# A change to a kernel

A Trainium2 kernel in raw Bass. Each change is traced through the code before it is run; then its result is given, and at the end why.

## The inputs

From the reference program:

~~~python
kernel_name = 'mk_gps_d2_gnn_r32_f79c3d'
~~~

The reference program's inputs, by name, type and shape:

~~~text
x: float32 [625, 256]
src: int32 [20000]
dst: int32 [20000]
L0_gnn_W: float32 [4, 256, 64]
L0_gnn_a_src: float32 [4, 64]
L0_gnn_a_dst: float32 [4, 64]
L0_mix_kln_weight: float32 [8, 1, 32]
L0_mix_kln_bias: float32 [8, 1, 32]
L0_mix_vln_weight: float32 [8, 1, 32]
L0_mix_vln_bias: float32 [8, 1, 32]
L0_ffn_Wr: float32 [256, 8]
L0_ffn_br: float32 [8]
L0_ffn_W1: float32 [8, 256, 256]
L0_ffn_b1: float32 [8, 256]
L0_ffn_g1: float32 [8, 256]
L0_ffn_be1: float32 [8, 256]
L0_ffn_m1: float32 [8, 256]
L0_ffn_v1: float32 [8, 256]
L0_ffn_W2: float32 [8, 256, 256]
L0_ffn_b2: float32 [8, 256]
L0_ffn_g2: float32 [8, 256]
L0_ffn_be2: float32 [8, 256]
L0_ffn_m2: float32 [8, 256]
L0_ffn_v2: float32 [8, 256]
L0_ffn_Wo: float32 [8, 256, 256]
L0_ffn_bo: float32 [8, 256]
L1_gnn_W1: float32 [256, 512]
L1_gnn_b1: float32 [512]
L1_gnn_W2: float32 [512, 512]
L1_gnn_b2: float32 [512]
L1_gnn_W3: float32 [512, 512]
L1_gnn_b3: float32 [512]
L1_gnn_Wfc: float32 [512, 256]
L1_gnn_bfc: float32 [256]
L1_mix_Wq: float32 [256, 8, 256]
L1_mix_bq: float32 [8, 256]
L1_mix_Wk: float32 [256, 8, 256]
L1_mix_bk: float32 [8, 256]
L1_mix_Wv: float32 [256, 8, 256]
L1_mix_bv: float32 [8, 256]
L1_mix_Wo: float32 [8, 256, 256]
L1_mix_bo: float32 [256]
L1_mix_proj: float32 [256, 256]
L1_mix_W1: float32 [256, 256]
L1_mix_bias1: float32 [256]
L1_mix_W2: float32 [256, 256]
L1_mix_bias2: float32 [256]
L1_mix_g1: float32 [256]
L1_mix_beta1: float32 [256]
L1_mix_g2: float32 [256]
L1_mix_beta2: float32 [256]
L1_ffn_router_w1: float32 [256, 128]
L1_ffn_router_b1: float32 [128]
L1_ffn_router_w2: float32 [128, 6]
L1_ffn_router_b2: float32 [6]
L1_ffn_expert_w1: float32 [6, 256, 256]
L1_ffn_expert_b1: float32 [6, 256]
L1_ffn_expert_w2: float32 [6, 256, 256]
L1_ffn_expert_b2: float32 [6, 256]
L1_ffn_expert_w3: float32 [6, 256, 256]
L1_ffn_expert_b3: float32 [6, 256]
~~~

## The kernel

This version passes the check below. Parts that the changes do not touch are left out, as marked.

~~~python
from contextlib import ExitStack
import numpy as np
import concourse.bass as bass
from concourse import mybir
F32 = mybir.dt.float32
F16 = mybir.dt.float16
F32R = mybir.dt.float32r
BF16 = mybir.dt.bfloat16
I32 = mybir.dt.int32
ALU = mybir.AluOpType
ACT = mybir.ActivationFunctionType
AX = mybir.AxisListType
N = 625
R = 125
T = N // R
# ... lines 16 to 18 left out
NF = 628
# ... lines 20 to 23 left out
BANK = 512
LO = 313
HI = N - LO
FIELD = 12
GROUP = 32
GROUPS = CHUNKS // GROUP
UNROLL = 10
SCALAR_HOT = (1, 4, 7)
BODIES, PER_BODY = (GROUP - 2) // UNROLL, len(SCALAR_HOT)
assert GROUP * EP < 2 ** FIELD and (GROUP - 2) % UNROLL == 0 and GROUPS * GROUP == CHUNKS
PASSES = ((0, 0), (1, 0), (0, 1))
GH, GO = 4, 64
# ... lines 36 to 40 left out
class Own:
    def __init__(self, eng, sem):
        self.eng, self.sem, self.count = eng, sem, 0
    def add(self, instruction):
        self.count += 1
        instruction.then_inc(self.sem, 1)
    def settle(self):
        self.eng.wait_ge(self.sem, self.count)
class Scope:
# ... lines 50 to 57 left out
    def sem(self, name):
        return self.nc.alloc_semaphore(f"{self.part}_{name}")
# ... lines 60 to 65 left out
def rest(engine, parts, whole, at=()):
# ... lines 67 to 69 left out
def product(pe, nc, outs, blocks, left, right, left_low=(), right_low=(), more=False):
    for n, (i, j) in enumerate(PASSES):
# ... lines 72 to 75 left out
        for k in range(blocks):
            for to, at in outs:
                mm = nc.tensor.matmul(to, left(i, k), right(j, k)[:, at], start=n == 0 and k == 0,
# ... lines 79 to 102 left out
def count_edges_and_mix(nc, inp, g):
    with ExitStack() as ctx:
        a = Scope(nc, ctx, "count")
# ... lines 106 to 109 left out
        node_no = a.sb("node_no", [EP, N + 1], F16)
        away = a.sb("away", [EP, len(SCALAR_HOT), LO + 1], F16)
        hot_dst = a.sb("hot_dst", [EP, GROUP, N + 1], BF16)
        hot_src = a.sb("hot_src", [EP, GROUP, LO + 1], BF16)
        packed = a.sb("packed", [R, 2, T, LO], I32)
        total = a.sb("total", [R, T, N], I32)
        total_lo, total_hi = total[:, :, 0:LO], total[:, :, LO:N]
# ... lines 117 to 128 left out
        x_in, edges_in, gat_in, mix_in = (a.sem(n) for n in ("x_in", "edges_in", "gat_in", "mix_in"))
        consts, zeros = a.sem("consts"), a.sem("zeros")
        earlier_counts = a.sem("earlier_counts")
        hot, src_hot, away_ready, split_edges, hot_used, counted, unloaded, decoded, summed = (
            a.sem(n) for n in ("hot", "src_hot", "away_ready", "split_edges", "hot_used", "counted", "unloaded", "decoded", "summed"))
        vec = a.sem("vec")
        xn_ready, xt_mm, xt_ready, h_mm, h_ready = (a.sem(n) for n in ("xn_ready", "xt_mm", "xt_ready", "h_mm", "h_ready"))
        dev_ready, sq_ready, kv_in, kv_ready, kv_mm, kv_block, out_mm, base = (
            a.sem(n) for n in ("dev_ready", "sq_ready", "kv_in", "kv_ready", "kv_mm", "kv_block", "out_mm", "base"))
        dn_ready, pool = a.sem("dn_ready"), a.sem("pool")
# ... lines 139 to 151 left out
        def _(pool_eng):
            own = Own(pool_eng, pool)
            nc.gpsimd.iota(node_no[:], [[1, N + 1]], base=0, channel_multiplier=0,
                           allow_small_or_imprecise_dtypes=True).then_inc(consts, 1)
            nc.gpsimd.memset(g.ones[:], 1.0).then_inc(consts, 1)
            pool_eng.wait_ge(consts, 2)
            nc.gpsimd.affine_select(out=g.ident[:], in_=g.ones[:], compare_op=ALU.is_equal, fill=0.0, base=0,
                                    pattern=[[-1, P]], channel_multiplier=1).then_inc(consts, 1)
            nc.gpsimd.memset(kv[:], 0.0).then_inc(zeros, 1)
            nc.gpsimd.memset(g.xT[:, :, N:NF], 0.0).then_inc(zeros, 1)
            nc.gpsimd.memset(g.edges[:, :, N:NF], 0.0).then_inc(zeros, 1)
            nc.gpsimd.memset(g.edgesT[:, :, N:NF], 0.0).then_inc(zeros, 1)
            nc.gpsimd.memset(g.h[:, :, :, GO:GO + 1], 1.0).then_inc(zeros, 1)
            def add_counts(n):
                pool_eng.wait_ge(decoded, n + 1)
                if n >= 2:
                    pool_eng.wait_ge(summed, n - 1)
# ... lines 169 to 173 left out
            pool_eng.wait_ge(xn_ready, T)
            nc.gpsimd.tensor_tensor(g.x1[:], g.x[:], g.xn[:], ALU.add).then_inc(base, 1)
            pool_eng.wait_ge(sq_ready, 1)
# ... lines 177 to 181 left out
            pool_eng.wait_ge(dn_ready, 1)
            pool_eng.wait_ge(mix_in, 64)
            flat = dev[:].rearrange("p t h o -> p t (h o)")
            for wt, bias, to in ((ln_w[0], ln_w[1], key), (ln_w[2], ln_w[3], val)):
                own.add(nc.gpsimd.tensor_tensor(to[:], flat, wt[:].unsqueeze(1).to_broadcast([R, T, D]), ALU.mult))
            own.settle()
            for wt, bias, to in ((ln_w[0], ln_w[1], key), (ln_w[2], ln_w[3], val)):
                nc.gpsimd.tensor_tensor(to[:], to[:], bias[:].unsqueeze(1).to_broadcast([R, T, D]), ALU.add).then_inc(kv_in, 1)
# ... lines 190 to 192 left out
        def _(dve):
            own = Own(dve, vec)
# ... lines 195 to 205 left out
            def one_hots(group, i, last=False, src=True):
                if group and last:
                    dve.wait_ge(counted, T * group)
                elif group:
                    dve.wait_ge(hot_used, i + ((GROUP - 1) * (group - 1) + 1))
                c = i + GROUP * group
# ... lines 212 to 216 left out
                ins.then_inc(hot, 1)
            def one_hot_group(group):
                one_hots(group, 0)
                with dve.Fori(0, (GROUP - 2) // UNROLL) as i:
                    for j in range(UNROLL):
                        one_hots(group, i * UNROLL + (j + 1), src=j not in SCALAR_HOT)
                one_hots(group, GROUP - 1, last=True)
            def decode(group):
                dve.wait_ge(unloaded, T * (group + 1))
                if group >= 2:
                    dve.wait_ge(summed, group - 1)
                to_low, to_high = (low[:], high[:, :, 0:HI]) if group else (total_lo, total_hi)
                nc.vector.tensor_single_scalar(to_low, packed[:, group % 2], 2 ** FIELD - 1, ALU.bitwise_and)
                nc.vector.tensor_single_scalar(to_high, packed[:, group % 2, :, 0:HI], FIELD, ALU.logical_shift_right).then_inc(decoded, 1)
# ... lines 231 to 254 left out
            for av, to in ((av_src, g.score_src), (av_dst, g.score_dst)):
                own.add(nc.vector.tensor_tensor(prod[:], g.h[:, :, :, 0:GO], av[:].unsqueeze(1).to_broadcast([R, T, GH, GO]), ALU.mult))
                own.settle()
                own.add(nc.vector.tensor_reduce(to[:], prod[:], AX.X, ALU.add))
# ... lines 259 to 270 left out
            nc.vector.tensor_tensor(g.edges[:, :, 0:LO], g.edges[:, :, 0:LO], low[:], ALU.add)
            nc.vector.tensor_tensor(g.edges[:, :, LO:N], g.edges[:, :, LO:N], high[:, :, 0:HI], ALU.add)
        @block.scalar
        def _(act):
            def source_hots(group):
                with act.Fori(0, BODIES) as body:
                    before = body * PER_BODY + group * BODIES * PER_BODY
                    act.wait_ge(src_hot, before + 1)
                    for n, j in enumerate(SCALAR_HOT):
                        c = body * UNROLL + (j + 1 + GROUP * group)
                        nc.scalar.activation(away[:, n], node_no[:, 0:LO + 1], ACT.Abs, bias=neg_column[:, bass.ds(c, 1)]).then_inc(away_ready, 1)
                    for n, j in enumerate(SCALAR_HOT):
                        i = body * UNROLL + (j + 1)
                        c = i + GROUP * group
                        if group:
                            act.wait_ge(hot_used, i + ((GROUP - 1) * (group - 1) + 1))
                        act.wait_ge(away_ready, before + (n + 1))
                        nc.scalar.activation(hot_src[:, bass.ds(i, 1), :].rearrange("p a n -> p (a n)"), away[:, n], ACT.Relu,
                                             bias=field[:, bass.ds(c, 1)], scale=neg_field[:, bass.ds(c, 1)]).then_inc(src_hot, 1)
            def unload(group):
                for t in range(T):
                    act.wait_ge(counted, T * group + t + 1)
                    if group >= 2:
                        act.wait_ge(decoded, group - 1)
                    nc.scalar.copy(packed[:, group % 2, t], cnt[t][0:R, 0:LO]).then_inc(unloaded, 1)
            act.wait_ge(consts, 1)
            act.wait_ge(split_edges, 1)
            nc.scalar.mul(neg_column[:], column[:], -1.0)
            nc.scalar.mul(neg_field[:], field[:], -1.0).then_inc(src_hot, 1)
            source_hots(0)
            source_hots(1)
            unload(0)
            source_hots(2)
            unload(1)
            act.wait_ge(xt_mm, 1)
            nc.scalar.copy(g.xT[:, 0, 0:4 * R], aux[0][:, 0:4 * R])
            nc.scalar.copy(g.xT[:, 1, 0:4 * R], aux[2][:, 0:4 * R])
            nc.scalar.copy(g.xT[:, :, 4 * R:N], aux[1][:, 0:2 * R].rearrange("p (k n) -> p k n", k=KB)).then_inc(xt_ready, 1)
            act.wait_ge(zeros, 5)
            for i in range(3):
                n = min(2, T - 2 * i)
                act.wait_ge(h_mm, min(2 * i + 2, T))
                nc.scalar.copy(g.h[:, 2 * i:2 * i + n, :, 0:GO],
                               aux[i][0:R, 0:n * D].rearrange("p (t h o) -> p t h o", t=n, h=GH)).then_inc(h_ready, 1)
            source_hots(3)
            unload(2)
            source_hots(4)
            unload(3)
            act.wait_ge(kv_mm, 2)
            act.wait_ge(zeros, 1)
            for k in range(KB):
                for b in range(P // MO):
                    q = slice(b * MO, (b + 1) * MO)
                    last = nc.scalar.mul(kv[q, k, q], aux[k][q, q], 1.0 / N)
            last.then_inc(kv_block, 1)
            act.wait_ge(summed, GROUPS - 2)
            nc.scalar.copy(g.edges[:, :, 0:N], total[:]).then_inc(earlier_counts, 1)
            unload(4)
        @block.tensor
        def _(pe):
            def count(group, i, first=False, last=False):
                for t in range(T):
                    if first and group:
                        pe.wait_ge(unloaded, T * (group - 1) + t + 1)
                    mm = nc.tensor.matmul(cnt[t][0:R, 0:LO], hot_dst[:, bass.ds(i, 1), t * R:(t + 1) * R].rearrange("p a n -> p (a n)"),
                                          hot_src[:, bass.ds(i, 1), 0:LO].rearrange("p a n -> p (a n)"), start=first, stop=last)
                    if last:
                        mm.then_inc(counted, 1)
                if not last:
                    mm.then_inc(hot_used, 1)
# ... lines 341 to 351 stand in the diff
            count_group(1)
            pe.wait_ge(xn_ready, T)
            pe.wait_ge(consts, 3)
            for t in range(T):
                for k in range(KB):
                    bank, at = (aux[2 * k], t * R) if t < 4 else (aux[1], k * R)
                    mm = nc.tensor.transpose(bank[:, at:at + R], g.xn[:, t, k * P:(k + 1) * P], g.ident[0:R, 0:R])
            mm.then_inc(xt_mm, 1)
            pe.wait_ge(xt_ready, 1)
            pe.wait_ge(gat_in, 64)
            for t in range(T):
                for k in range(KB):
                    mm = nc.tensor.matmul(aux[t // 2][0:R, (t % 2) * D:(t % 2 + 1) * D], g.xT[:, k, t * R:(t + 1) * R],
                                          w_gat[:, k].rearrange("p h o -> p (h o)"), start=k == 0, stop=k == KB - 1)
                mm.then_inc(h_mm, 1)
            count_group(2)
            count_group(3)
            pe.wait_ge(kv_in, 2)
            pe.wait_ge(h_ready, 3)
            for k in range(KB):
                for t in range(T):
                    mm = nc.tensor.matmul(aux[k][:, 0:P], key[:, t, k * P:(k + 1) * P], val[:, t, k * P:(k + 1) * P],
                                          start=t == 0, stop=t == T - 1)
                mm.then_inc(kv_mm, 1)
            pe.wait_ge(kv_block, 1)
            for t in range(T):
                for k in range(KB):
                    at = (t % 2) * D + k * P
                    mm = nc.tensor.matmul(aux[t // 2][0:R, at:at + P], g.xT[:, k, t * R:(t + 1) * R], kv[:, k], start=True, stop=True)
                mm.then_inc(out_mm, 1)
            count_group(4)
def attend(nc, inp, g):
    with ExitStack() as ctx:
        a = Scope(nc, ctx, "gat")
        mask = a.sb("mask", [R, T, NF])
        diag = a.sb("diag", [R, 3, NF])
        junk = a.sb("junk", [R, 2, NF])
        top = a.sb("top", [R, T, GH])
        above, below, src_leak = a.sb("above", [R, T, GH]), a.sb("below", [R, T, GH]), a.sb("src_leak", [R, T, GH])
        e_pos, e_neg = a.sb("e_pos", [R, 2, T, NF]), a.sb("e_neg", [R, 2, T, NF])
        sumsT = a.sb("sumsT", [GO + 1, NF])
        den = a.sb("den", [R, 2, T])
        agg = a.sb("agg", [R, 2, T, GO])
        par = a.sb("par", [E0, 2, len(BATCH_NORM), D])
        exponent = a.sb("exponent", [P, 2, KB * E0])
        slot = [a.ps(f"slot{i}", [P, 2, BANK]) for i in range(3)]
        out = a.ps("agg_ps", [P, 2, BANK])
        SRC, ABOVE, BELOW = range(3)
# ... lines 400 to 408 stand in the diff
            for layer in range(2):
                for i, name in enumerate(BATCH_NORM):
                    sp.dma_start(par[:, layer, i], inp[f"L0_ffn_{name}{layer + 1}"]).then_inc(par_in, 16)
        @block.gpsimd
        def _(pool_eng):
            own = Own(pool_eng, pool)
# ... lines 415 to 421 stand in the diff
                    pool_eng.wait_ge(row_mm, n - 2)
                score = (g.score_src, above, below)[kind]
# ... lines 424 to 429 stand in the diff
            own.add(nc.gpsimd.tensor_single_scalar(var, var, 1e-3, ALU.add))
            own.add(nc.gpsimd.tensor_tensor(bias, bias, mean, ALU.subtract))
            own.settle()
            own.add(nc.gpsimd.tensor_tensor(var, var, exponent[:], ALU.pow))
            own.settle()
            own.add(nc.gpsimd.tensor_tensor(scale, scale, var, ALU.mult))
            own.settle()
            own.add(nc.gpsimd.tensor_tensor(bias, bias, scale, ALU.mult))
            own.settle()
            nc.gpsimd.tensor_tensor(bias, bias, shift, ALU.add)
            pool_eng.wait_ge(degrees, T)
            nc.gpsimd.tensor_single_scalar(g.deg[:], g.deg[:], 1.0, ALU.add).then_inc(degrees, 1)
            pool_eng.wait_ge(degrees, T + 1)
# ... lines 443 to 462 stand in the diff
                    mm = nc.tensor.matmul(slot[kind][0:R, c, 0:CH], g.ones[0:R, 0:R], diag[:, n % 3, c * CH:(c + 1) * CH],
                                          start=True, stop=True)
                mm.then_inc(row_mm, 1)
            def aggregate(h):
                if h:
                    pe.wait_ge(agg_used, h)
                for s in range(T):
                    pe.wait_ge(weights, T * h + s + 1)
                    for c in range(2):
                        mm = nc.tensor.matmul(out[0:GO + 1, c, 0:CH], g.h[:, s, h, :], e_pos[:, h % 2, s, c * CH:(c + 1) * CH],
                                              start=s == 0, stop=s == T - 1)
                mm.then_inc(agg_mm, 1)
            def turn_back(h):
                pe.wait_ge(sums_copied, h + 1)
                for t in range(T):
# ... lines 478 to 484 stand in the diff
                for i in range(len(BATCH_NORM)):
                    for k in range(KB):
                        at = ((layer * len(BATCH_NORM) + i) * KB + k) * E0
                        mm = nc.tensor.transpose(out[:, 0, at:at + E0], par[:, layer, i, k * P:(k + 1) * P], g.ident[0:E0, 0:E0])
            mm.then_inc(par_mm, 1)
            for kind, h in ORDER[4:7]:
                row(kind, h)
            pe.wait_ge(par_ready, 1)
            aggregate(0)
            for kind, h in ORDER[7:10]:
                row(kind, h)
            turn_back(0)
            aggregate(1)
            for kind, h in ORDER[10:]:
                row(kind, h)
            turn_back(1)
            aggregate(2)
            turn_back(2)
            aggregate(3)
            turn_back(3)
        @block.scalar
# ... lines 506 to 513 stand in the diff
                for kind, e, score, done in ((ABOVE, e_pos, g.score_src, above_used), (BELOW, e_neg, src_leak, below_used)):
                    act.wait_ge(row_mm, ORDER.index((kind, h)) + 1)
                    for s in range(T):
                        nc.scalar.activation(halves(e[:, h % 2, s]), slot[kind][0:R, :, 0:CH], ACT.Exp,
                                             bias=score[:, s, h:h + 1]).then_inc(done, 1)
            def copy_sums(h):
                act.wait_ge(agg_mm, h + 1)
                nc.scalar.copy(halves(sumsT[:]), out[0:GO + 1, :, 0:CH]).then_inc(sums_copied, 1)
            act.wait_ge(leaked, 1)
            exponentials(0)
            act.wait_ge(par_mm, 1)
            nc.scalar.copy(g.affine[:].rearrange("p l i e -> p (l i e)"), out[:, 0, 0:2 * len(BATCH_NORM) * KB * E0]).then_inc(par_ready, 1)
            exponentials(1)
            copy_sums(0)
            exponentials(2)
            copy_sums(1)
            exponentials(3)
            copy_sums(2)
            copy_sums(3)
        @block.vector
        def _(dve):
            own = Own(dve, vec)
            own.add(nc.vector.tensor_scalar(mask[:], g.edges[:], 0.0, NONE, ALU.is_equal, ALU.mult))
            own.settle()
            def levels(h):
                dve.wait_ge(row_mm, ORDER.index((SRC, h)) + 1)
                for t in range(T):
                    n = T * h + t
                    if n >= 2:
                        dve.wait_ge(maxed, n - 1)
                    nc.vector.tensor_tensor_reduce(halves(junk[:, n % 2]), halves(mask[:, t]), slot[SRC][0:R, :, 0:CH],
                                                   1.0, NONE, ALU.add, ALU.max, top[:, t, h:h + 1]).then_inc(maxed, 1)
                dve.wait_ge(maxed, T * (h + 1))
                best, score = top[:, :, h], g.score_dst[:, :, h]
                own.add(nc.vector.scalar_tensor_tensor(best, best, 0.1 * NONE, best, ALU.is_gt, ALU.mult))
                own.settle()
                own.add(nc.vector.tensor_tensor(best, best, score, ALU.add))
                own.settle()
                own.add(nc.vector.scalar_tensor_tensor(best, best, LEAK, best, ALU.mult, ALU.max))
                own.settle()
                nc.vector.tensor_tensor(above[:, :, h], score, best, ALU.subtract)
                nc.vector.scalar_tensor_tensor(below[:, :, h], score, LEAK, best, ALU.mult, ALU.subtract).then_inc(level_ready, 1)
            def weigh(h):
                dve.wait_ge(copied, T)
                for s in range(T):
# ... lines 559 to 566 stand in the diff
                b = h % 2
                sums = out[0:R, 0, 0:T * (GO + 1)].rearrange("p (t o) -> p t o", t=T)
                own.add(nc.vector.tensor_single_scalar(den[:, b], sums[:, :, GO], 1e-9, ALU.max))
                own.settle()
                own.add(nc.vector.reciprocal(den[:, b], den[:, b]))
                own.settle()
                nc.vector.tensor_tensor(agg[:, b], sums[:, :, 0:GO], den[:, b].unsqueeze(2).to_broadcast([R, T, GO]), ALU.mult).then_inc(agg_used, 1)
                dve.wait_ge(agg_used, h + 1)
                to = g.x1[:, :, h * GO:(h + 1) * GO]
                own.add(nc.vector.scalar_tensor_tensor(to, agg[:, b], 0.0, to, ALU.max, ALU.add))
            levels(0)
            levels(1)
            weigh(0)
            levels(2)
            weigh(1)
            finish(0)
            levels(3)
            weigh(2)
            finish(1)
            weigh(3)
            finish(2)
            for s in range(T):
                nc.vector.tensor_reduce(g.deg[:, s:s + 1], g.edgesT[:, s], AX.X, ALU.add).then_inc(degrees, 1)
            finish(3)
class Shared:
    def __init__(self, a):
        self.ident, self.ones = a.sb("ident", [P, P]), a.sb("ones", [P, P])
        self.xn, self.x1 = a.sb("xn", [R, T, D]), a.sb("x1", [R, T, D])
        self.xT = a.sb("xT", [P, KB, NF])
        self.edges = a.sb("edges", [R, T, NF])
        self.deg = a.sb("deg", [R, T])
        self.affine = a.sb("affine", [P, 2, len(BATCH_NORM), KB * E0])
        self.stats, self.mv = a.sb("stats", [R, T, 6]), a.sb("mv", [R, T, 2])
        self.rstd, self.minus_half = a.sb("rstd", [R, T]), a.sb("minus_half", [R, T])
        self.var_ready, self.rstd_ready = a.sem("var_ready"), a.sem("rstd_ready")
def share_attention(g, a):
    g.x = a.sb("x", [R, T, D])
    g.edgesT = a.sb("edgesT", [R, T, NF])
    g.h = a.sb("h", [R, T, GH, GO + 1])
    g.score_src, g.score_dst = a.sb("score_src", [R, T, GH]), a.sb("score_dst", [R, T, GH])
def share_layer1(g, a):
    g.xn_parts = a.parts("xn", [R, T, D])
    g.adj = a.parts("adj", [R, T, NF])
    g.att = a.sb("att", [R, T, D])
def run_experts(nc, inp, g, layer, nth):
    pre = f"L{layer}_ffn_"
    top2 = layer == 1
    names = ("expert_w1", "expert_w2", "expert_w3") if top2 else ("W1", "W2", "Wo")
    W = [inp[pre + n] for n in names]
    E = W[0].shape[0]
    PAIRS = E // 2
    BANKS = (T + 1) // 2
    with ExitStack() as ctx:
        a = Scope(nc, ctx, f"ffn{layer}")
        raw = [[a.sb(f"raw{s}_{m}", [P, KB, D]) for m in range(3)] for s in range(2)]
        w = [[a.parts(f"w{s}_{m}", [P, KB, D]) for m in range(3)] for s in range(2)]
# ... lines 623 to 633 left out
        gateT = a.sb("gateT", [E, N])
# ... lines 635 to 641 left out
        par_in, gate_in, w_in = a.sem("par_in"), a.sem("gate_in"), [a.sem(f"w_in{s}") for s in range(2)]
        xn_ready, xt_mm, xt_ready, xt_hi = (a.sem(n) for n in ("xn_ready", "xt_mm", "xt_ready", "xt_hi"))
        order_ready, par_mm, par_ready, rh_mm, rh_ready = (
            a.sem(n) for n in ("order_ready", "par_mm", "par_ready", "rh_mm", "rh_ready"))
        logit_mm, shifted, exped, gt_mm, gt_ready = (
            a.sem(n) for n in ("logit_mm", "shifted", "exped", "gt_mm", "gt_ready"))
        fm_done, fm_free, rt_done, rt_free = (a.sem(n) for n in ("fm_done", "fm_free", "rt_done", "rt_free"))
        w_hi, w_lo, hid_hi, hid_lo, xt_lo, pads = (a.sem(n) for n in ("w_hi", "w_lo", "hid_hi", "hid_lo", "xt_lo", "pads"))
        vec, pool = a.sem("vec"), a.sem("pool")
        block = ctx.enter_context(nc.Block())
        @block.sync
        def _(sp):
# ... lines 654 to 657 left out
            if top2:
                for m in range(2):
                    sp.dma_start(par[:, m], inp[pre + f"expert_b{m + 1}"]).then_inc(par_in, 16)
# ... lines 661 to 670 left out
            with sp.Fori(0, PAIRS - 1) as i:
# ... lines 672 to 677 left out
        def _(pool_eng):
            own = Own(pool_eng, pool)
            for part in range(2):
                nc.gpsimd.memset(xT_parts[part][:, :, N:NF].bitcast(F32), 0.0).then_inc(pads, 1)
            deviation(nc, own, g, nth, 1e-5)
            for m in range(3):
                pool_eng.wait_ge(w_hi, m + 1)
                rest(nc.gpsimd, w[0][m], raw[0][m]).then_inc(w_lo, 1)
            for k in range(KB):
                pool_eng.wait_ge(xt_lo, k + 1)
# ... lines 688 to 691 left out
            def split_weights(e, s):
                for m in range(3):
                    pool_eng.wait_ge(w_hi, e * 3 + (m + 1))
                    rest(nc.gpsimd, w[s][m], raw[s][m]).then_inc(w_lo, 1)
            split_weights(1, 1)
            with pool_eng.Fori(0, PAIRS - 1) as i:
# ... lines 698 to 700 left out
        def _(dve):
            own = Own(dve, vec)
            normalize(nc, own, g, nth, g.x1, g.xn, xn_ready)
            for k in range(KB):
                dve.wait_ge(xt_hi, k + 1)
                for c, at in ((0, slice(0, 4 * R)), (1, slice(4 * R, N))):
# ... lines 707 to 781 left out
            def expert(e, s, more=True, last=False):
# ... lines 783 to 789 left out
                if last:
                    for b in range(BANKS):
# ... lines 792 to 794 left out
                        to = g.x1[:, 2 * b:2 * b + n]
                        nc.vector.tensor_tensor(to, to, rt[b][0:R, 0:n * D].rearrange("p (t d) -> p t d", t=n), ALU.add).then_inc(rt_free, 1)
# ... lines 797 to 799 left out
            with dve.Fori(0, PAIRS - 1) as i:
# ... lines 801 to 805 left out
        def _(act):
            if top2:
                act.wait_ge(par_mm, 1)
                nc.scalar.copy(par_col[:].rearrange("p m e -> p (m e)"), rt[0][:, 0:2 * KB * E]).then_inc(par_ready, 1)
            act.wait_ge(w_in[0], 48)
            for m in range(3):
                nc.scalar.copy(w[0][m][0][:], raw[0][m][:]).then_inc(w_hi, 1)
            for k in range(KB):
                act.wait_ge(xt_mm, k + 1)
                nc.scalar.copy(xT_parts[0][:, k, 0:4 * R], fm[k][:, 0, 0:4 * R])
                nc.scalar.copy(xT_parts[0][:, k, 4 * R:N], fm[k][:, 1, 0:R]).then_inc(xt_hi, 1)
            if top2:
                act.wait_ge(par_ready, 1)
            def unload(e, m):
                for k in range(KB):
# ... lines 821 to 823 left out
                    for to, done in ((hid_parts[m][0], hid_hi), (hid[m], fm_free)):
                        nc.scalar.activation(halves(to[:, k]), fm[k][:, :, 0:CH], ACT.Relu,
# ... lines 826 to 838 left out
            with act.Fori(0, E - 2) as e:
# ... lines 840 to 842 left out
            nc.scalar.copy(gateT[:, 0:4 * R], aux[0:E, 0:4 * R]).then_inc(gt_ready, 1)
# ... lines 844 to 846 left out
            nc.scalar.copy(gateT[:, 4 * R:N], aux[0:E, 0:R]).then_inc(gt_ready, 1)
            unload(E - 1, 1)
        @block.tensor
        def _(pe):
            if top2:
                pe.wait_ge(par_in, 32)
                for m in range(2):
                    for k in range(KB):
                        at = (m * KB + k) * E
                        mm = nc.tensor.transpose(rt[0][:, at:at + E], par[:, m, k * P:(k + 1) * P], g.ident[0:E, 0:E])
                mm.then_inc(par_mm, 1)
            for k in range(KB):
                for t in range(T):
                    pe.wait_ge(xn_ready, t + 1)
                    mm = nc.tensor.transpose(fm[k][:, t // 4, t % 4 * R:(t % 4 + 1) * R], g.xn[:, t, k * P:(k + 1) * P], g.ident[0:R, 0:R])
                mm.then_inc(xt_mm, 1)
            def hidden(e, m, s, first=False):
                src, src_lo = (xT_parts, xt_lo) if m == 0 else (hid_parts[0], hid_lo)
                for f in range(KB):
# ... lines 866 to 870 left out
                    for n, (i, j) in enumerate(PASSES):
                        if f == 0 and n == 0:
                            pe.wait_ge(w_hi, e * 3 + (m + 1))
                        elif f == 0 and i:
                            pe.wait_ge(w_lo, e * 3 + (m + 1))
                        for k in range(KB):
                            if f == 0 and m == 1 and n == 0:
                                pe.wait_ge(hid_hi, e * 4 + (k + 1))
                            elif f == 0 and j:
# ... lines 880 to 900 left out
            if top2:
                pe.wait_ge(par_ready, 1)
# ... lines 903 to 921 left out
            with pe.Fori(0, PAIRS - 1) as i:
                pair(i * 2)
            for t in range(4):
                mm = nc.tensor.transpose(aux[0:E, t * R:(t + 1) * R], gate[:, t], g.ident[0:R, 0:R])
# ... lines 926 to 930 left out
            nc.tensor.transpose(aux[0:E, 0:R], gate[:, 4], g.ident[0:R, 0:R]).then_inc(gt_mm, 1)
# ... lines 932 to 940 left out
def run_heads(nc, inp, g, nth):
# ... lines 942 to 949 left out
    with ExitStack() as ctx:
# ... lines 951 to 975 left out
        proj_in, bias_in, w_in = a.sem("proj_in"), a.sem("bias_in"), [a.sem(f"w_in{m}") for m in range(4)]
        w_hi, w_lo = [a.sem(f"w_hi{m}") for m in range(4)], [a.sem(f"w_lo{m}") for m in range(4)]
        (xn_ready, xt_mm, xt_hi, xt_lo, consts, proj_mm, proj_hi, proj_lo, hb_mm, hb_ready, fm_done, fm_free, squared, qk_lo,
         summed, aux_done, sqk_ready, uk_done, uk_exp, pk_ready, pq_ready, px_done, px_hi, px_lo, kvt_done,
         kvt_whole, kvt_hi, kvt_lo, z_ready, z_bias_ready, q_sum_ready, kvo_done, kvo_hi, kvo_lo, out_done, out_free, rec_ready, vec, pool, diag_ready, dinv_mm,
         loops_added, adj_ready, adj_hi) = (a.sem(n) for n in (
# ... lines 982 to 984 left out
             "kvo_lo", "out_done", "out_free", "rec_ready", "vec", "pool", "diag_ready", "dinv_mm", "loops_added", "adj_ready", "adj_hi"))
        block = ctx.enter_context(nc.Block())
        @block.sync
        def _(sp):
# ... lines 989 to 1002 left out
            with sp.Fori(0, H - 1) as h:
# ... lines 1004 to 1007 left out
        def _(pool_eng):
            own = Own(pool_eng, pool)
            nc.gpsimd.memset(dinv_diag[:, N:NF], 0.0).then_inc(consts, 1)
# ... lines 1011 to 1013 left out
            for part in range(2):
                nc.gpsimd.memset(xT[part][:, :, N:NF].bitcast(F32), 0.0).then_inc(consts, 1)
                nc.gpsimd.memset(kvo[part][:, :, D + 1:ROW].bitcast(F32), 0.0).then_inc(consts, 1)
            for t in range(T):
                at = slice(t * R, (t + 1) * R)
                nc.gpsimd.tensor_tensor(g.edges[:, t, at], g.edges[:, t, at], g.ident[0:R, 0:R], ALU.add).then_inc(loops_added, 1)
            deviation(nc, own, g, nth, 1e-5)
            def weights_low(h, m):
                pool_eng.wait_ge(w_hi[m], h + 1)
                rest(nc.gpsimd, wgt[m], raw[m]).then_inc(w_lo[m], 1)
            def qk_low(h, what, f):
                pool_eng.wait_ge(fm_free, h * 6 + (2 * what + f + 1))
# ... lines 1026 to 1043 left out
            with pool_eng.Fori(0, H - 1) as h:
                next_head(h + 1)
            for t in range(T):
                pool_eng.wait_ge(adj_hi, t + 1)
                rest(nc.gpsimd, g.adj, g.edges, (slice(None), t))
        @block.vector
        def _(dve):
            own = Own(dve, vec)
            normalize(nc, own, g, nth, g.x1, g.xn, xn_ready)
            dve.wait_ge(consts, 8)
            nc.vector.tensor_tensor(dinv_diag[:, 0:N].rearrange("p (t j) -> p t j", t=T),
                                    g.ident[0:R, 0:R].unsqueeze(1).to_broadcast([R, T, R]),
                                    g.deg[:].unsqueeze(2).to_broadcast([R, T, R]), ALU.mult).then_inc(diag_ready, 1)
            for k in range(KB):
                dve.wait_ge(xt_hi, k + 1)
                for c, at in ((0, slice(0, 4 * R)), (1, slice(4 * R, N))):
# ... lines 1060 to 1067 left out
            def sum_squares(h, what):
                dve.wait_ge(squared, h * 4 + (2 * what + 2))
                sq, to = (k_sq, k_sum) if what == 0 else (q_sq, q_sum)
                nc.vector.tensor_tensor(to[:], sq[:, 0], sq[:, 1], ALU.add).then_inc(summed, 1)
# ... lines 1072 to 1086 left out
            def adjacency(t):
                nc.vector.scalar_tensor_tensor(g.edges[:, t], g.edges[:, t], g.deg[:, t:t + 1], dinv_row[:], ALU.mult, ALU.mult).then_inc(adj_ready, 1)
            def head(h, last=False):
# ... lines 1090 to 1104 left out
                for m in range(KB):
                    nc.vector.tensor_tensor_reduce(junk[:, m], g.ident[:], aux[:, Z0 + m * P:Z0 + (m + 1) * P], 1.0, 0.0,
# ... lines 1107 to 1140 left out
            with dve.Fori(0, H - 1) as h:
# ... lines 1142 to 1144 left out
        def _(act):
            def weights_high(h, m):
                act.wait_ge(w_in[m], h * 16 + 16)
                nc.scalar.copy(wgt[m][0][:], raw[m][:]).then_inc(w_hi[m], 1)
# ... lines 1149 to 1151 left out
            nc.scalar.copy(projT[0][:].rearrange("p k m -> p (k m)"), rt[0][:]).then_inc(proj_hi, 1)
# ... lines 1153 to 1155 left out
            nc.scalar.copy(hb_col[:, 2].rearrange("p k h -> p (k h)"), aux[:, n:n + KB * H]).then_inc(hb_ready, 1)
            for k in range(KB):
                act.wait_ge(xt_mm, k + 1)
                nc.scalar.copy(xT[0][:, k, 0:4 * R], fm[k][:, 0, 0:4 * R])
                nc.scalar.copy(xT[0][:, k, 4 * R:N], fm[k][:, 1, 0:R]).then_inc(xt_hi, 1)
            act.wait_ge(hb_ready, 1)
            def unload_qk(h, f, what, bf):
# ... lines 1163 to 1165 left out
                for to, fun, done in ((sq, ACT.Square, squared), (parts[0], ACT.Identity, None), (whole, ACT.Identity, fm_free)):
                    ins = nc.scalar.activation(halves(to[:, f]), fm[f][:, :, 0:CH], fun, bias=bias, scale=SCALE)
# ... lines 1168 to 1177 left out
            def head(h, last=False):
# ... lines 1179 to 1190 left out
                nc.scalar.copy(pxT[0][:].rearrange("p k m -> p (k m)"), rt[0][:]).then_inc(px_hi, 1)
# ... lines 1192 to 1205 left out
            with act.Fori(0, H - 1) as h:
                head(h)
            head(H - 1, last=True)
            for t in range(T):
                act.wait_ge(adj_ready, t + 1)
                nc.scalar.copy(g.adj[0][:, t], g.edges[:, t]).then_inc(adj_hi, 1)
        @block.tensor
        def _(pe):
            pe.wait_ge(proj_in, 16)
            for m in range(KB):
                for k in range(KB):
                    mm = nc.tensor.transpose(rt[0][:, k * KD + m * P:k * KD + (m + 1) * P], proj[:, m, k * P:(k + 1) * P], g.ident[:])
            mm.then_inc(proj_mm, 1)
            pe.wait_ge(bias_in, 64)
            for i in range(3):
                for k in range(KB):
                    at = (i * KB + k) * H
                    mm = nc.tensor.transpose(aux[:, at:at + H], hb[:, i, k * P:(k + 1) * P], g.ident[0:H, 0:H])
            mm.then_inc(hb_mm, 1)
            for k in range(KB):
                for t in range(T):
                    pe.wait_ge(xn_ready, t + 1)
                    mm = nc.tensor.transpose(fm[k][:, t // 4, t % 4 * R:(t % 4 + 1) * R], g.xn[:, t, k * P:(k + 1) * P], g.ident[0:R, 0:R])
# ... lines 1229 to 1240 left out
            def query_features(h, f):
# ... lines 1242 to 1247 left out
                for j in range(2):
                    for to, at in both_halves(fm[f]):
                        mm = nc.tensor.matmul(to, minus_all[:], q_sum_parts[j][:, at], start=False, stop=j == 1)
# ... lines 1251 to 1310 left out
            with pe.Fori(0, H - 1) as h:
                head(h)
            head(H - 1, last=True)
def convolve(nc, inp, g, nth):
    DH = inp["L1_gnn_W2"].shape[0]
# ... lines 1316 to 1318 left out
    with ExitStack() as ctx:
# ... lines 1320 to 1329 left out
        row = a.sb("row", [R, 2, DH])
# ... lines 1331 to 1337 left out
        ff_in, w_in, bias_in = a.sem("ff_in"), [a.sem(f"w_in{i}") for i in range(4)], a.sem("bias_in")
        fm_done, fm_free = a.sem("fm_done"), [a.sem(f"fm_free{b}") for b in range(2)]
        (zeros, w_hi, w_lo, agg_hi, h3_whole_ready, norm_done, att_ready, at_mm, at_ready, ff_mm,
         row_mm, row_added, row_hi, row_lo, vec, pool) = (a.sem(n) for n in (
             "zeros", "w_hi", "w_lo", "agg_hi", "h3_whole_ready", "norm_done", "att_ready", "at_mm",
             "at_ready", "ff_mm", "row_mm", "row_added", "row_hi", "row_lo", "vec", "pool"))
# ... lines 1344 to 1364 left out
        def _(pool_eng):
            own = Own(pool_eng, pool)
            nc.gpsimd.memset(attT[:, :, N:NF], 0.0).then_inc(zeros, 1)
            for i in range(4):
                pool_eng.wait_ge(w_hi, i + 1)
# ... lines 1370 to 1374 left out
        def _(dve):
            own = Own(dve, vec)
# ... lines 1377 to 1381 left out
            def hidden_rows(layer):
                def low(t):
                    v = T * layer + t
                    dve.wait_ge(row_hi, v + 1)
                    nc.vector.scalar_tensor_tensor(hid[1][:, t], row[:, v % 2], 0.0, hid[0][:, t].bitcast(F32),
                                                   ALU.max, ALU.subtract).then_inc(row_lo, 1)
                for t in range(T):
                    v = T * layer + t
                    dve.wait_ge(row_mm, v + 1)
                    if v >= 2:
                        dve.wait_ge(row_lo, v - 1)
                    nc.vector.tensor_tensor(row[:, v % 2], rt[v % 3][0:R, 0:DH], bg[:, layer], ALU.add).then_inc(row_added, 1)
# ... lines 1394 to 1422 left out
            for b in range(3):
                n = min(2, T - 2 * b)
                dve.wait_ge(ff_mm, b + 1)
                to = g.att[:, 2 * b:2 * b + n]
                nc.vector.tensor_tensor(to, to, aux[0:R, 0:n * D].rearrange("p (t d) -> p t d", t=n), ALU.add).then_inc(att_ready, 1)
# ... lines 1428 to 1442 left out
            for t in range(T):
                v = 2 * T + t
                dve.wait_ge(row_mm, v + 1)
                nc.vector.tensor_tensor(g.x1[:, t], g.x1[:, t], rt[v % 3][0:R, 0:D], ALU.add).then_inc(row_added, 1)
        @block.scalar
        def _(act):
            def weights_high(i):
                act.wait_ge(w_in[i], 16)
                nc.scalar.copy(wg[i][0][:], raw[i]).then_inc(w_hi, 1)
            def agg_high(first, f):
                u = first + f
                act.wait_ge(fm_done, u + 1)
                nc.scalar.copy(halves(aggT[0][:, f]), fm[u % 2][:, :, 0:CH]).then_inc(agg_hi, 1)
            def hidden_high(layer):
                for t in range(T):
                    v = T * layer + t
                    act.wait_ge(row_added, v + 1)
                    nc.scalar.activation(hid[0][:, t], row[:, v % 2], ACT.Relu).then_inc(row_hi, 1)
# ... lines 1461 to 1467 left out
            for n in range(3):
                act.wait_ge(at_mm, n + 1)
                if n < 2:
                    nc.scalar.copy(attT[:, n, 0:4 * R], aux[:, 0:4 * R]).then_inc(at_ready, 1)
                else:
                    nc.scalar.copy(attT[:, :, 4 * R:N], aux[:, 0:KB * R].rearrange("p (k j) -> p k j", k=KB)).then_inc(at_ready, 1)
# ... lines 1474 to 1484 left out
            for f in range(HB):
# ... lines 1486 to 1489 left out
                for to, done in ((h3_whole[:, f % 2], h3_whole_ready), (h3T[0][:, f], fm_free[u % 2])):
                    nc.scalar.activation(halves(to), fm[u % 2][:, :, 0:CH], ACT.Relu, bias=bg3[:, f:f + 1]).then_inc(done, 1)
        @block.tensor
        def _(pe):
# ... lines 1494 to 1502 left out
            def to_rows(layer, blocks, src, w, cols):
                for t in range(T):
# ... lines 1505 to 1507 left out
                    product(pe, nc, [(rt[v % 3][0:R, 0:cols], slice(0, cols))], blocks,
                            lambda i, k: src[i][:, k, t * R:(t + 1) * R], lambda j, k: w[j][:, k]).then_inc(row_mm, 1)
# ... lines 1510 to 1519 left out
            for n in range(3):
                if n:
                    pe.wait_ge(at_ready, n)
                for j in range(4 if n < 2 else KB):
                    t, k = (j, n) if n < 2 else (4, j)
                    mm = nc.tensor.transpose(aux[:, j * R:(j + 1) * R], g.att[:, t, k * P:(k + 1) * P], g.ident[0:R, 0:R])
# ... lines 1526 to 1531 left out
            for f in range(KB):
                outs = next_fm(FF + f)
                for k in range(KB):
                    for to, at in outs:
                        mm = nc.tensor.matmul(to, w_ff[0][:, k, f * P:(f + 1) * P], attT[:, k, at], start=k == 0, stop=k == KB - 1)
# ... lines 1537 to 1554 left out
def store(nc, g, out):
    with ExitStack() as ctx:
        a = Scope(nc, ctx, "store")
        stored = a.sem("stored")
# ... lines 1559 to 1578 left out
def kernel(**inputs):
# ... lines 1580 to 1583 left out
    for name, value in inputs.items():
        value = np.ascontiguousarray(value)
        arrays[f"in_{name}"] = value
        inp[name] = nc.dram_tensor(f"in_{name}", value.shape, mybir.dt.from_np(value.dtype), kind="ExternalInput").ap()
    out = nc.dram_tensor("out", inputs["x"].shape, F32, kind="ExternalOutput").ap()
    gps_two_layers(nc, inp, out)
    return run_bass_kernel_spmd(nc, [arrays], core_ids=[0]).results[0]["out"]
~~~

## The check

Each version is built for the chip and then run in the instruction-level simulator with its race detector on. The run must end, and the outputs must be finite and agree with the reference within bounds. A version can fail by a data race, a semaphore race, a deadlock, NaN or inf, wrong values, a read of memory that it has not written, or a refusal by the build. The simulator fills memory that was never written with NaN and refuses most reads of bytes that still belong to an earlier tile. The race detector takes semaphore waits and drains, with what follows from them, as order. Queue order serves between TensorE's matmuls and transposes, except in the row-tile case below; on another engine it does not order a compute instruction's write after an earlier compute instruction's read, whatever the distance. It also counts as data races, when nothing orders them, two engines on one PSUM bank and 32-partition quadrant, reads included; two matmuls from different row tiles of one tiling mode into one bank and quadrant; and two Pool instructions in which different Q7 cores both read or both write the same 16 partitions, the cores being counted from each operand's start partition. A wait on an engine's compute instruction covers its earlier compute instructions. Most reads of SBUF or PSUM bytes last written under another tensor's name are refused, padding included.

## Change 1, to the kernel above

~~~diff
--- before.py
+++ after.py
@@ -341,11 +341,19 @@
             def count_group(group):
                 pe.wait_ge(hot, GROUP * group + 1)
                 count(group, 0, first=True)
-                with pe.Fori(0, BODIES) as i:
-                    pe.wait_ge(hot, i * UNROLL + (UNROLL + GROUP * group + 1))
-                    pe.wait_ge(src_hot, i * PER_BODY + (BODIES * group * PER_BODY + PER_BODY + 1))
+                peeled = 0
+                if group == 0:
+                    peeled = 1
                     for j in range(UNROLL):
-                        count(group, i * UNROLL + (j + 1))
+                        pe.wait_ge(hot, j + 2)
+                        if j in SCALAR_HOT:
+                            pe.wait_ge(src_hot, SCALAR_HOT.index(j) + 2)
+                        count(group, j + 1)
+                with pe.Fori(0, BODIES - peeled) as i:
+                    pe.wait_ge(hot, (i + peeled) * UNROLL + (UNROLL + GROUP * group + 1))
+                    pe.wait_ge(src_hot, (i + peeled) * PER_BODY + (BODIES * group * PER_BODY + PER_BODY + 1))
+                    for j in range(UNROLL):
+                        count(group, i * UNROLL + (peeled * UNROLL + j + 1))
                 pe.wait_ge(hot, GROUP * (group + 1))
                 count(group, GROUP - 1, last=True)
             count_group(0)
@@ -400,9 +408,11 @@
         ORDER = ((SRC, 0), (SRC, 1), (ABOVE, 0), (BELOW, 0), (SRC, 2), (ABOVE, 1), (BELOW, 1), (SRC, 3),
                  (ABOVE, 2), (BELOW, 2), (ABOVE, 3), (BELOW, 3))
         assert GH == 4
+        TURN = (slot[ABOVE], slot[BELOW], out)
+        DVE_MAX = 3
         (turned, copied, degrees, diag_made, row_mm, above_used, below_used, weights, agg_mm, sums_copied, back_mm, agg_used, vec, maxed,
-         leaked, level_ready, par_in, par_mm, par_ready, pool) = (a.sem(n) for n in ("turned", "copied", "degrees", "diag_made", "row_mm", "above_used", "below_used", "weights",
-                                       "agg_mm", "sums_copied", "back_mm", "agg_used", "vec", "maxed", "leaked", "level_ready", "par_in", "par_mm", "par_ready", "pool"))
+         leaked, compared, level_ready, par_in, par_mm, par_ready, pool) = (a.sem(n) for n in ("turned", "copied", "degrees", "diag_made", "row_mm", "above_used", "below_used", "weights",
+                                       "agg_mm", "sums_copied", "back_mm", "agg_used", "vec", "maxed", "leaked", "compared", "level_ready", "par_in", "par_mm", "par_ready", "pool"))
         block = ctx.enter_context(nc.Block())
         @block.sync
         def _(sp):
@@ -415,7 +425,15 @@
             nc.gpsimd.tensor_single_scalar(src_leak[:], g.score_src[:], LEAK, ALU.mult).then_inc(leaked, 1)
             for i in range(3):
                 nc.gpsimd.memset(diag[:, i, N:NF], 0.0)
+            def larger(h):
+                for s in range(DVE_MAX, T):
+                    pool_eng.wait_ge(above_used, T * h + s + 1)
+                    pool_eng.wait_ge(below_used, T * h + s + 1)
+                    b = h % 2
+                    nc.gpsimd.tensor_tensor(e_pos[:, b, s], e_pos[:, b, s], e_neg[:, b, s], ALU.max).then_inc(compared, 1)
             for n, (kind, h) in enumerate(ORDER):
+                if n in (7, 10):
+                    larger((n - 7) // 3)
                 if kind != SRC:
                     pool_eng.wait_ge(level_ready, h + 1)
                 if n >= 3:
@@ -424,6 +442,8 @@
                 nc.gpsimd.tensor_tensor(diag[:, n % 3, 0:N].rearrange("p (t j) -> p t j", t=T),
                                         g.ident[0:R, 0:R].unsqueeze(1).to_broadcast([R, T, R]),
                                         score[:, :, h:h + 1].to_broadcast([R, T, R]), ALU.mult).then_inc(diag_made, 1)
+            larger(2)
+            larger(3)
             own.add(nc.gpsimd.memset(exponent[:], -0.5))
             pool_eng.wait_ge(par_ready, 1)
             bias, scale, shift, mean, var = (g.affine[:, :, i] for i in range(len(BATCH_NORM)))
@@ -443,20 +463,22 @@
             nc.gpsimd.tensor_tensor(g.deg[:], g.deg[:], g.minus_half[:], ALU.pow)
         @block.tensor
         def _(pe):
-            for s in range(T):
-                if s >= 3:
-                    pe.wait_ge(copied, s - 2)
-                for t in range(T):
-                    to = slot[s % 3][0:R, t // 4, (t % 4) * R:(t % 4 + 1) * R]
-                    mm = nc.tensor.transpose(to, g.edges[:, t, s * R:(s + 1) * R], g.ident[0:R, 0:R])
-                mm.then_inc(turned, 1)
+            def turn_edges():
+                for s in range(T):
+                    if s >= 3:
+                        pe.wait_ge(copied, s - 2)
+                    for t in range(T):
+                        to = TURN[s % 3][0:R, t // 4, (t % 4) * R:(t % 4 + 1) * R]
+                        mm = nc.tensor.transpose(to, g.edges[:, t, s * R:(s + 1) * R], g.ident[0:R, 0:R])
+                    mm.then_inc(turned, 1)
             def row(kind, h):
                 n = ORDER.index((kind, h))
                 pe.wait_ge(diag_made, n + 1)
-                if h == 0:
+                if kind == SRC:
+                    if h:
+                        pe.wait_ge(maxed, T * h)
+                elif h == 0:
                     pe.wait_ge(copied, T)
-                elif kind == SRC:
-                    pe.wait_ge(maxed, T * h)
                 else:
                     pe.wait_ge(above_used if kind == ABOVE else below_used, T * h)
                 for c in range(2):
@@ -478,7 +500,9 @@
                     mm = nc.tensor.transpose(out[0:R, 0, t * (GO + 1):(t + 1) * (GO + 1)], sumsT[:, t * R:(t + 1) * R],
                                              g.ident[0:GO + 1, 0:GO + 1])
                 mm.then_inc(back_mm, 1)
-            for kind, h in ORDER[:4]:
+            row(*ORDER[0])
+            turn_edges()
+            for kind, h in ORDER[1:4]:
                 row(kind, h)
             pe.wait_ge(par_in, 16 * 2 * len(BATCH_NORM))
             for layer in range(2):
@@ -506,8 +530,8 @@
         def _(act):
             for s in range(T):
                 act.wait_ge(turned, s + 1)
-                nc.scalar.copy(g.edgesT[:, s, 0:4 * R], slot[s % 3][0:R, 0, 0:4 * R])
-                nc.scalar.copy(g.edgesT[:, s, 4 * R:N], slot[s % 3][0:R, 1, 0:R]).then_inc(copied, 1)
+                nc.scalar.copy(g.edgesT[:, s, 0:4 * R], TURN[s % 3][0:R, 0, 0:4 * R])
+                nc.scalar.copy(g.edgesT[:, s, 4 * R:N], TURN[s % 3][0:R, 1, 0:R]).then_inc(copied, 1)
             def exponentials(h):
                 if h >= 2:
                     act.wait_ge(agg_mm, h - 1)
@@ -559,8 +583,11 @@
                     dve.wait_ge(above_used, T * h + s + 1)
                     dve.wait_ge(below_used, T * h + s + 1)
                     b = h % 2
-                    own.add(nc.vector.tensor_tensor(e_pos[:, b, s], e_pos[:, b, s], e_neg[:, b, s], ALU.max))
-                    own.settle()
+                    if s < DVE_MAX:
+                        own.add(nc.vector.tensor_tensor(e_pos[:, b, s], e_pos[:, b, s], e_neg[:, b, s], ALU.max))
+                        own.settle()
+                    else:
+                        dve.wait_ge(compared, (T - DVE_MAX) * h + s - DVE_MAX + 1)
                     nc.vector.scalar_tensor_tensor(e_pos[:, b, s], e_pos[:, b, s], 1.0, g.edgesT[:, s], ALU.min, ALU.mult).then_inc(weights, 1)
             def finish(h):
                 dve.wait_ge(back_mm, h + 1)
~~~

### Trace

1. Hunks in order.
   - `count_group`: group 0's first loop body is peeled into ten Python trips with finer waits on `hot` and `src_hot`. The loop then runs `BODIES - peeled` trips.
   - Names: `TURN = (slot[ABOVE], slot[BELOW], out)`, `DVE_MAX = 3` and a new semaphore `compared`.
   - Pool: new `larger(h)` does the max of `e_pos` and `e_neg` for s = 3, 4. It is called at n = 7, at n = 10, and twice after the loop.
   - TensorE: the transposes move into `turn_edges()` and write to `TURN`. `row` no longer waits on `copied` for (SRC, 0). The order becomes row 0, turn_edges, rows 1 to 3.
   - ScalarE: the copies read `TURN`.
   - VectorE `weigh`: s < 3 keeps its own max; s = 3, 4 wait on `compared`.

2. Peeled counts, indices. GROUP = 32 and UNROLL = 10, so BODIES = 3. Entry 0 comes first, the peel covers entries 1 to 10, and `Fori(0, 2)` uses `i * UNROLL + (peeled * UNROLL + j + 1)`: 11 to 20 at i = 0 and 21 to 30 at i = 1. Entry 31 is last. For groups 1 to 4, peeled = 0 gives the old 1 to 30. The number of `hot_used` increments is unchanged, 31 a group.

3. Peeled counts, waits. VectorE increments `hot` once per entry in entry order, so entry j+1 is ready at `hot` = j+2, which is the value waited for. `src_hot` starts at 1 from the `neg_field` multiply, and then each Relu adds one: entry 2 gives 2, entry 5 gives 3, entry 8 gives 4. The waits for j = 1, 4, 7 are `SCALAR_HOT.index(j) + 2` = 2, 3, 4. For the other j the source half is made by VectorE (`src=j not in SCALAR_HOT`) and `hot` covers it. In the loop at i = 0 the waits are 10 + 11 = 21 and 3 + 4 = 7; entry 20 needs 21 and the second body's last Relu gives 7. Every value agrees. Python integers inside `bass.ds(i, 1)` are already used by `count(group, 0, first=True)`, and scaled sums already appear through `pair(i * 2)`.

4. PSUM homes. Each slot and `out` is `[P, 2, BANK]`, two banks, eight in all. `TURN[s % 3]` puts s = 0, 3 in slot[ABOVE], s = 1, 4 in slot[BELOW] and s = 2 in `out`. The largest column is 4·125 = 500 in bank half 0. Reuse at s = 3 waits `copied` 1 and at s = 4 waits `copied` 2. `copied` sits on the second copy of each s, and a wait covers ScalarE's earlier copy. ScalarE reads the same `TURN[s % 3]`.

5. Does `out` get overwritten before s = 2 is copied? The parameter transposes into `out` come after rows ORDER[1:4], which contain (ABOVE, 0) and (BELOW, 0). Both have h == 0 and a kind other than SRC, so `pe.wait_ge(copied, T)` is met before those transposes. That same wait protects slot[ABOVE] and slot[BELOW].

6. Row (SRC, 0) without the `copied` wait. It writes slot[SRC], which `TURN` does not use, and nothing earlier in this block uses it. Its operand `diag[:, 0]` is complete at `diag_made` 1, the pad memsets being earlier on the Pool queue and covered by that wait. VectorE's `levels(0)` may now read slot[SRC] while TensorE fills slot[ABOVE], slot[BELOW] and `out`; the Trainium skill's PSUM page makes a collision a matter of bank × quadrant, and these banks differ. Row (SRC, 1) waits `maxed` 5, so the reads are done. (SRC, 2) waits 10 and (SRC, 3) waits 15. `row_mm` still advances in ORDER order.

7. Pool operands. `larger` is a two-input fp32 max on SBUF tiles, no PSUM. All operands start at partition 0, so each core keeps its own partitions. `e_pos` and `e_neg` for s = 3 are fully written by the Exp activations over `halves`. `above_used` and `below_used` at T·h + s + 1 are waited on first: h = 0, s = 3 waits 4 and s = 4 waits 5.

8. Count of `compared`. Pool adds two per h. VectorE waits for `2h + s - 2`: h = 0 gives 1, 2; h = 1 gives 3, 4; h = 3 gives 7, 8. Only Pool increments it, in the same order, so no other increment can satisfy a wait.

9. Is `e_neg` now safe from being overwritten under Pool's read? Exponentials(2) writes buffer 0 after `agg_mm` 1. Aggregate(0) waits weights 1 to 5; weights 4 and 5 come after VectorE's waits on `compared` 1 and 2, which follow Pool's reads. The chain Pool, VectorE, TensorE, ScalarE is made of semaphore waits throughout. The same chain covers `e_pos`, and h = 3 repeats it through `agg_mm` 2.

10. Could Pool's longer waits close a cycle? At n = 7 Pool has made diagonals 0 to 6.
    - Larger(0) needs exponentials(0), which needs `row_mm` 4 and `leaked`. Diagonals 2 and 3 need `level_ready` 1; row 0 feeds that before turn_edges.
    - Diagonals 5 and 6 need `level_ready` 2, set by `levels(1)` before VectorE enters `weigh(0)`. So `compared` 1 and 2 arrive while VectorE waits.
    - Aggregate(0) follows rows 4 to 6 on TensorE, and none of these needs `weigh(0)`.

11. Second call, n = 10. Pool must pass n = 8 and 9, needing `level_ready` 3 and `row_mm` 7. `levels(2)` precedes `weigh(1)` and needs row (SRC, 2), `row_mm` 5, issued before aggregate(0). Exponentials(1) needs `row_mm` 7 and no aggregate. So `compared` 3 and 4 are reachable. `finish(0)` then waits for turn_back(0), after rows 7 to 9, whose diagonals exist by then.

12. Later calls. Pool's n = 10 and 11 need `level_ready` 4 from `levels(3)`, which precedes `weigh(2)`, and `row_mm` 8 and 9. Larger(2) then needs exponentials(2), which waits `agg_mm` 1 and `row_mm` 10; all are behind TensorE's earlier work. Larger(3) needs exponentials(3), with `agg_mm` 2 and `row_mm` 12. Aggregate(1) needs `finish(0)` and `weigh(1)`, both before `weigh(2)`, and rows 10 and 11 follow it, waiting for `above_used` and `below_used` 15. `weigh(3)` then gets `compared` 7 and 8. No cycle appears. The batch-norm arithmetic after larger(3) gates nothing that the printed waits of this block need earlier; `degrees` comes last.

13. VectorE neighbours. For s < 3 the settle remains. For s = 3, 4 the Pool result is ordered by `compared`, and the in-place multiply by `g.edgesT` still follows `copied` T. The max is elementwise on the same operands, so the values do not change. One more semaphore is a small growth; the scope's release lines are left out.

14. Weighing. No fault appeared in the indices, bank reuse, orders or wait graph. The riskiest access is Pool's in-place write and its `e_neg` read beside ScalarE's next Exp into that buffer; `dve.wait_ge(compared, (T - DVE_MAX) * h + s - DVE_MAX + 1)`, feeding `weights` and `agg_mm`, closes it. The forecast is that the version should pass.

Verdict before the run: it passes the check (chance of passing: 90 in 100).

### Result

The version was refused by the build.

~~~text
AssertionError: tensor_tensor on nc.gpsimd: max with in0 dt.float32, in1 dt.float32 and out dt.float32 has no Pool-engine datapath: with a floating-point out the Pool engine runs only pow, or add, subtract and mult on floating-point inputs (neuron-cc: NCC_IBIR766 "the Pool engine only supports pow/add/subtract/mult for float TensorTensor", or NCC_IXCG966 / NCC_IXCG083 when in0 is a 32- or 64-bit integer); use nc.vector.tensor_tensor
  line 1598, in gps_two_layers: attend(nc, inp, g)
  line 422, in attend: @block.gpsimd
  line 436, in _: larger((n - 7) // 3)
  line 433, in larger: nc.gpsimd.tensor_tensor(e_pos[:, b, s], e_pos[:, b, s], e_neg[:, b, s], ALU.max).then_inc(compared, 1)
~~~

## Trying a fix

The build refuses the instruction at line 433 of `larger`, reached from `larger((n - 7) // 3)`: a Pool `tensor_tensor` with `ALU.max` on float32 `e_pos` and `e_neg`. For a `tensor_tensor` with a float output Pool has only pow, or add, subtract and mult on float inputs. The change moved that max to Pool; all four calls of `larger` build it for s = 3 and 4. A repair that keeps the change's move to Pool must leave Pool a legal share of this work. A subtract on Pool would still leave VectorE two operations. The multiply by `g.edgesT` is legal there, so VectorE can do clamp and max in one instruction, counted by `weights`, and Pool the multiply, counted by `compared`. `aggregate` must then wait for `compared` at s = 3 and 4.

~~~diff
--- before.py
+++ after.py
@@ -428,8 +428,7 @@
             def larger(h):
                 for s in range(DVE_MAX, T):
-                    pool_eng.wait_ge(above_used, T * h + s + 1)
-                    pool_eng.wait_ge(below_used, T * h + s + 1)
+                    pool_eng.wait_ge(weights, T * h + s + 1)
                     b = h % 2
-                    nc.gpsimd.tensor_tensor(e_pos[:, b, s], e_pos[:, b, s], e_neg[:, b, s], ALU.max).then_inc(compared, 1)
+                    nc.gpsimd.tensor_tensor(e_pos[:, b, s], e_pos[:, b, s], g.edgesT[:, s], ALU.mult).then_inc(compared, 1)
             for n, (kind, h) in enumerate(ORDER):
                 if n in (7, 10):
@@ -490,5 +489,8 @@
                     pe.wait_ge(agg_used, h)
                 for s in range(T):
-                    pe.wait_ge(weights, T * h + s + 1)
+                    if s < DVE_MAX:
+                        pe.wait_ge(weights, T * h + s + 1)
+                    else:
+                        pe.wait_ge(compared, (T - DVE_MAX) * h + s - DVE_MAX + 1)
                     for c in range(2):
                         mm = nc.tensor.matmul(out[0:GO + 1, c, 0:CH], g.h[:, s, h, :], e_pos[:, h % 2, s, c * CH:(c + 1) * CH],
@@ -587,7 +589,7 @@
                         own.add(nc.vector.tensor_tensor(e_pos[:, b, s], e_pos[:, b, s], e_neg[:, b, s], ALU.max))
                         own.settle()
+                        nc.vector.scalar_tensor_tensor(e_pos[:, b, s], e_pos[:, b, s], 1.0, g.edgesT[:, s], ALU.min, ALU.mult).then_inc(weights, 1)
                     else:
-                        dve.wait_ge(compared, (T - DVE_MAX) * h + s - DVE_MAX + 1)
-                    nc.vector.scalar_tensor_tensor(e_pos[:, b, s], e_pos[:, b, s], 1.0, g.edgesT[:, s], ALU.min, ALU.mult).then_inc(weights, 1)
+                        nc.vector.scalar_tensor_tensor(e_pos[:, b, s], e_pos[:, b, s], 1.0, e_neg[:, b, s], ALU.min, ALU.max).then_inc(weights, 1)
             def finish(h):
                 dve.wait_ge(back_mm, h + 1)
~~~

Pool now runs only a float mult. Each semaphore keeps one writer: `weights` rises five a head, `compared` two. Pool's multiply follows `weights`, and TensorE follows `compared`, so ScalarE's overwrite after `agg_mm` stays ordered. VectorE no longer waits on Pool inside `weigh`, and the diagonals needed there precede each call. The negative branch loses its clamp for s = 3 and 4, harmless unless it overflows where the edge is zero. A later refusal or race in the change remains possible. Chance of passing: 86 in 100.

The patched version passed the check.

The run confirms that the build accepts Pool's multiply and that the new waits are free of races and deadlock, though the patched version was not run on a chip. It cures the fault and keeps Pool's share for s = 3 and 4, as a multiply. It gives up the clamp at 1.0 on `e_neg` there, so rounding can also leave a weight just above 1. The names `larger` and `compared` no longer fit their use.

## Why change 1 failed

The deciding rule is the build's: a Pool `tensor_tensor` with a floating-point out has no max. Before the change, `weigh` ran this max on `nc.vector` for all five s, and that choice of engine kept these lines legal. Where the operands lie and which waits surround the instruction make no difference to the refusal.

On a chip. The build refuses this version, so no program exists and nothing reaches a chip.

The trace in hindsight. Step 7 went wrong: "`larger` is a two-input fp32 max on SBUF tiles, no PSUM". It checked memory, partitions and producers, and assumed without checking that Pool can do max. Step 14 then ranked an ordering risk as the greatest and wrongly forecast a pass.

Printed code held a warning, though not the rule: every visible Pool `tensor_tensor` of the kernel before the change uses `ALU.add`, `ALU.subtract`, `ALU.mult` or `ALU.pow`, while each visible floating-point `ALU.max` is on `nc.vector`. A new pairing of engine and operation needed its own legality check.

Steps 8 to 12 on `compared` and the wait graph concern an instruction that the build never accepted. In the patched version VectorE signals Pool through `weights`, and TensorE waits on `compared`, so that graph had to be traced afresh. Steps 2 to 6, on the peel and `TURN`, concern code that the patched version keeps.

To carry over. When a change moves an elementwise operation to the Pool engine, check the ALU operation and dtypes against what Pool accepts before tracing any order. By the build's message, a `tensor_tensor` with a floating-point out there runs only pow, or add, subtract and mult on floating-point inputs, so max stays on `nc.vector`.
